# A change to a kernel

A Trainium2 kernel in raw Bass. Each change is traced through the code before it is run; then its result is given, and at the end why.

## The inputs

From the reference program:

~~~python
kernel_name = 'mk_macaron_d1_jaxref_r4_b8b996'
~~~

The reference program's inputs, by name, type and shape:

~~~text
L0_attn_x: float32 [2, 2048, 256]
L0_attn_in_proj_w: float32 [1024, 256]
L0_attn_conv_w: float32 [512, 1, 4]
L0_attn_conv_b: float32 [512]
L0_attn_x_proj_w: float32 [272, 512]
L0_attn_dt_proj_w: float32 [128, 16]
L0_attn_dt_proj_b: float32 [128]
L0_attn_A_log: float32 [128]
L0_attn_D: float32 [512]
L0_attn_C_proj_w: float32 [512, 128]
L0_attn_out_proj_w: float32 [256, 512]
L0_ffn_w_gate: int32 [768, 256]
L0_ffn_w_up: int32 [768, 256]
L0_ffn_w_down: int32 [256, 768]
~~~

## The kernel

This version passes the check below. Parts that the changes do not touch are left out, as marked.

~~~python
from contextlib import ExitStack
import concourse.bass as bass
from concourse import mybir
P = 128
B, L, D = 2, 2048, 256
TILE = 512
NB = TILE // P
STEPS = L // TILE
KD = D // P
HID = 768
HC = HID // P
INNER = 512
# ... lines 13 to 28 left out
LAST = 2 * STEPS
def has(part, h):
    return {"A": -1 <= h <= LAST - 2, "B": 0 <= h <= LAST - 1, "C": 1 <= h <= LAST}[part]
ORDER = (("iz0", "B"), ("ix0", "B"), ("ix1", "B"), ("ix2", "B"), ("turn0", "C"), ("iz1", "B"), ("turn1", "C"),
# ... lines 33 to 39 left out
         ("out10", "B"), ("turn0", "Bnext"), ("turn1", "Bnext"), ("out11", "B"))
FIRST = (("fill", "g0", -1), ("fill", "u0", -1), ("fill", "g1", -1), ("fill", "u1", -1), ("count0", "", -1),
# ... lines 42 to 49 left out
         ("fill", "x0", -1), ("fill", "c0", -1), ("fill", "o0", -1), ("turn0", "Bnext", -1),
         ("turn1", "Bnext", -1), ("gate2", "A", 0), ("ix0", "B", 0), ("up1", "A", 0), ("ix1", "B", 0),
# ... lines 52 to 56 left out
         ("out00", "B", 0), ("out01", "B", 0), ("out10", "B", 0), ("turn0", "Bnext", 0), ("turn1", "Bnext", 0),
# ... lines 58 to 69 left out
def tensor_order(h):
    return [(what, part, h) for what, part in ORDER if has("A" if part == "Bnext" else part, h)]
PARTS = [(w, j) for w in "gud" for j in range(HC // 2)]
FILLS = [part for what, part, h in FIRST if what == "fill"]
def plan():
# ... lines 75 to 80 left out
    for what, part, h in (*FIRST, *middle, *FINAL):
# ... lines 82 to 86 left out
        elif what == "fill":
            last = "w_dve" if part[:-1] in ("i", "x", "t") else "w_act"
            count[last] += 1
            reader[take("ring", part, h)] = (last, count[last])
        elif what[:-1] in ("gate", "up"):
# ... lines 92 to 123 left out
    def before(self, what, part="B"):
# ... lines 125 to 129 left out
def macaron(nc, x, in_w, conv_w, conv_b, xp_w, dt_w, dt_b, a_log, d_skip, c_w, out_w, wg, wu, wd, out):
    with ExitStack() as ctx:
# ... lines 132 to 165 left out
        ST, MV, VE, RS = ({k: sb(f"{name}_{k}", [P, NB, *w]) for k in ("A", "Bnext", "C")}
# ... lines 167 to 187 left out
        A = sb("a", [P, 1])
        NM = sb("nm", [P, 1], I32)
        IA = sb("ia", [P, 1])
# ... lines 191 to 255 left out
        small = sem("small")
        const_ready = sem("const_ready")
        zeroed = sem("zeroed")
        res_done = sem("res_done")
        st_ready, mv_ready, ve_ready, rs_ready = ({k: sem(f"{name}_{k}") for k in ("A", "Bnext", "C")}
# ... lines 261 to 276 left out
        ex_ready, bm_ready = sem("ex_ready"), sem("bm_ready")
# ... lines 278 to 306 left out
                    sp.dma_start(XPRE[g.f][:, :, :], xrows(g.f, g.tile("A"))).then_inc(ld_x[g.f], 16)
# ... lines 308 to 318 left out
                        sp.dma_start(orows(g.f, g.tile("C"))[:, blocks, :], X[g.f][:, blocks, :])\
# ... lines 320 to 325 left out
        def _(pool):
# ... lines 327 to 356 left out
            def half(g):
# ... lines 358 to 381 left out
                if A:
                    root(g, "Bnext", 0)
                    root(g, "Bnext", 1)
            before, start, late, last = Half(-1), Half(0), Half(LAST - 1), Half(LAST)
# ... lines 386 to 393 left out
            root(before, "Bnext", 0)
            root(before, "Bnext", 1)
# ... lines 396 to 398 left out
            root(start, "Bnext", 0)
            root(start, "Bnext", 1)
# ... lines 401 to 411 left out
            root(last, "C", 0)
            root(last, "C", 1)
            hidden_low(last, "C", (0, 1, 2, 3, 4, 5))
        @block.scalar
        def _(act):
# ... lines 417 to 431 left out
            def fill(what):
# ... lines 433 to 438 left out
                elif w == "d":
                    act.wait_ge(const_ready, 1)
# ... lines 441 to 447 left out
                    act.activation(WXH[:, :, :].rearrange("p k n -> p (k n)"), bank[:, :], ACT.Copy).then_inc(w_hi, 1)
                elif w == "t":
                    act.activation(WR[:, :, 0:RANK], bank[:, 0:IC * RANK].rearrange("p (k r) -> p k r", k=IC), ACT.Copy)\
                        .then_inc(w_hi, 1)
                elif w == "c":
                    act.activation(WC[:, :], bank[:, :], ACT.Copy).then_inc(w_act, 1)
                else:
                    act.activation(WO[:, 2 * j:2 * j + 2, :], pair, ACT.Copy).then_inc(w_act, 1)
            def copy_rank():
                act.wait_ge(dt_turned, 1)
                act.activation(WDT[:, :], tp[0][:, 0:N], ACT.Copy).then_inc(dtt_ready, 1)
            def scale_x(n):
                act.wait_ge(xrow_ready, n + 1)
                if n == 0:
                    act.activation(NXS, NX, ACT.Copy, scale=XRS[:, 0:1]).then_inc(x_scaled, 1)
                else:
                    act.activation(XPS, XPD[0:RANK, :], ACT.Copy, scale=XRS[0:RANK, 1:2]).then_inc(rank_scaled, 1)
            def scale_row(c):
                act.wait_ge(rows_ready, 1)
                act.activation(NIS[:, c, :], NI[:, c, :], ACT.Copy, scale=RSC[:, c:c + 1]).then_inc(in_scaled, 1)
            def norm_hi(g, k, halves=range(KD)):
                for kc in halves:
                    act.wait_ge(t_full[kc], g.number("turn", k) + 1)
                    act.activation(XH[g.f][:, kc, :], tp[kc][:, :], ACT.Copy, scale=XS).then_inc(t_hi[kc], 1)
            def split_hi(g, halves):
                for j in halves:
                    act.wait_ge(xn_ready, 2 * g.number("norm", "A") + j + 1)
                    if j == 0:
                        wait(act, turned[0], 16 * g.number("split", "A"))
                    act.activation(XS16[:, 0, 2 * j:2 * j + 2, :], XN[:, 2 * j:2 * j + 2, :], ACT.Copy, scale=XS)\
                        .then_inc(s_hi, 1)
            def gate(g, k, chunks):
                first = HC * NUMBER["ffn", k, g.h]
                for c in chunks:
                    bank, uses = g.bank(f"gate{c}", k)
                    act.wait_ge(q_full[bank], uses)
                    wait(act, h_ready, HC * g.number("ffn", k) + c - 1)
                    act.activation(SG[:, (first + c) % 2, :], q[bank][:, :], ACT.Silu, scale=QUANT / XS)\
                        .then_inc(sg_ready, 1)
            def hidden_high(g, k, chunks):
                first = HC * NUMBER["ffn", k, g.h]
                for c in chunks:
                    act.wait_ge(h_ready, HC * g.number("ffn", k) + c + 1)
                    act.activation(HH[g.f][:, c, :], H[:, (first + c) % 3, :], ACT.Copy).then_inc(hh_ready, 1)
            def conv_begin(g, chunks):
                if g.h == 0:
                    act.wait_ge(const_ready, 2)
                wait(act, yu_half, IC * g.index(-1))
                for m in chunks:
                    bank, uses = g.bank(f"ix{m}")
                    act.wait_ge(q_full[bank], uses)
                    act.activation(XC[g.b][:, m, :], q[bank][:, :], ACT.Identity, bias=CB[:, m:m + 1],
                                   scale=RW3[:, m:m + 1]).then_inc(xc_begun, 1)
            def conv_in(g, chunks):
                wait(act, xi_free, g.index(-1))
                for m in chunks:
                    bank, uses = g.bank(f"ix{m}")
                    act.wait_ge(q_full[bank], uses)
                    act.activation(XI[g.b][:, m, TAPS - 1:TAPS - 1 + TILE], q[bank][:, :], ACT.Copy,
                                   scale=RIV[:, m:m + 1]).then_inc(xi_ready, 1)
            def conv_high(g, chunks):
                for m in chunks:
                    act.wait_ge(conv_step, (TAPS - 1) * (IC * g.index() + m + 1))
                    act.activation(XCH[:, m, :], XC[g.b][:, m, :], ACT.Copy).then_inc(xch_ready, 1)
            def silu_z(g, chunks):
                wait(act, yu_ready, IC * g.index(-1))
                for m in chunks:
                    bank, uses = g.bank(f"iz{m}")
                    act.wait_ge(q_full[bank], uses)
                    act.activation(SZ[g.b][:, m, :], q[bank][:, :], ACT.Silu,
                                   scale=RIV[:, IC + m:IC + m + 1]).then_inc(sz_ready, 1)
            def rank_in(g):
                bank, uses = g.bank("xp0")
                act.wait_ge(q_full[bank], uses)
                wait(act, ssm_step, SSM_STEPS * g.index())
                act.activation(RK[:, :], q[bank][:, :], ACT.Copy).then_inc(rk_ready, 1)
            def softplus_exp(g):
                act.wait_ge(pc_ready, g.index(1))
                act.activation(SP[:, :], SP[:, :], ACT.Exp).then_inc(ep_ready, 1)
            def softplus_log(g):
# ... lines 528 to 535 stand in the diff
            def decay_exp(g):
# ... lines 537 to 542 stand in the diff
            def half(g):
                B, C, A = g.has("B"), g.has("C"), g.has("A")
                ahead, prior = Half(g.h + 1), Half(g.h - 1)
                if B:
                    conv_begin(g, (0,))
                    conv_in(g, (0,))
                    conv_begin(g, (1,))
                    silu_z(g, (0,))
                    conv_in(g, (1,))
                    conv_begin(g, (2,))
                    conv_in(g, (2,))
                    silu_z(g, (1,))
                if C:
                    norm_hi(g, "C", (0, 1))
                if B:
                    silu_z(g, (2,))
                    conv_begin(g, (3,))
                    conv_in(g, (3,))
                if C:
                    gate(g, "C", (0,))
                if B:
                    conv_high(g, (0,))
                if C:
                    gate(g, "C", (1,))
                    hidden_high(g, "C", (0,))
                if B:
                    conv_high(g, (1,))
                if C:
                    hidden_high(g, "C", (1,))
                    gate(g, "C", (2,))
                    hidden_high(g, "C", (2,))
                    gate(g, "C", (3, 4))
                if B:
                    silu_z(g, (3,))
                    conv_high(g, (2,))
                if C:
                    hidden_high(g, "C", (3,))
                if B:
                    conv_high(g, (3,))
                if C:
                    gate(g, "C", (5,))
                    hidden_high(g, "C", (4,))
                if A and g.h > 0:
                    split_hi(g, (0,))
                if C:
                    hidden_high(g, "C", (5,))
                if A and g.h > 0:
# ... lines 590 to 595 stand in the diff
                    decay_relu(g)
                    decay_exp(g)
# ... lines 598 to 606 stand in the diff
                    gate(g, "A", (2,))
                if A and g.h > 0:
                    hidden_high(g, "A", (1,))
                if A:
                    gate(g, "A", (3,))
                    hidden_high(g, "A", (2, 3))
                    gate(g, "A", (4, 5))
                    hidden_high(g, "A", (4, 5))
                    norm_hi(g, "Bnext", (0, 1))
            before, start, late, last = Half(-1), Half(0), Half(LAST - 1), Half(LAST)
            cast("g", 0)
            cast("u", 0)
            fill("g0")
            cast("g", 1)
            cast("u", 1)
            fill("u0")
            cast("g", 2)
            fill("g1")
            fill("u1")
            cast("u", 2)
            fill("g2")
            norm_hi(before, "A", (0,))
            fill("u2")
            norm_hi(before, "A", (1,))
            gate(before, "A", (0, 1))
            hidden_high(before, "A", (0,))
            gate(before, "A", (2,))
            hidden_high(before, "A", (1,))
            gate(before, "A", (3,))
            norm_hi(start, "A", (0,))
            scale_row(0)
            scale_row(1)
            gate(before, "A", (4,))
            scale_row(2)
            norm_hi(start, "A", (1,))
            hidden_high(before, "A", (2,))
            scale_row(3)
            scale_row(4)
            gate(before, "A", (5,))
            fill("d0")
            fill("d1")
            scale_row(5)
            scale_row(6)
            fill("d2")
            scale_row(7)
            fill("i0")
            copy_rank()
            hidden_high(before, "A", (3,))
            fill("i2")
            hidden_high(before, "A", (4, 5))
            fill("i1")
            scale_x(0)
            scale_x(1)
            fill("i3")
            gate(start, "A", (0, 1))
            fill("x0")
            norm_hi(before, "Bnext", (0, 1))
            fill("c0")
            fill("o0")
            gate(start, "A", (2,))
            conv_begin(start, (0,))
            conv_in(start, (0,))
            conv_begin(start, (1,))
            conv_in(start, (1,))
            fill("o1")
            conv_begin(start, (2,))
            conv_in(start, (2,))
            fill("t0")
            conv_high(start, (0,))
            hidden_high(start, "A", (0,))
            conv_begin(start, (3,))
            silu_z(start, (0,))
            conv_in(start, (3,))
            conv_high(start, (1,))
            gate(start, "A", (3,))
            silu_z(start, (1,))
            hidden_high(start, "A", (1,))
# ... lines 684 to 698 stand in the diff
            norm_hi(start, "Bnext", (0, 1))
            for h in range(1, LAST - 1):
                half(Half(h))
            conv_begin(late, (0,))
            conv_in(late, (0,))
            conv_begin(late, (1,))
            silu_z(late, (0,))
            conv_in(late, (1,))
            conv_begin(late, (2,))
            conv_in(late, (2,))
            silu_z(late, (1,))
            norm_hi(late, "C", (0, 1))
            silu_z(late, (2,))
            conv_begin(late, (3,))
            conv_in(late, (3,))
            gate(late, "C", (0,))
            conv_high(late, (0,))
            gate(late, "C", (1,))
            hidden_high(late, "C", (0,))
            conv_high(late, (1,))
            hidden_high(late, "C", (1,))
            gate(late, "C", (2,))
            hidden_high(late, "C", (2,))
            gate(late, "C", (3, 4))
            silu_z(late, (3,))
            conv_high(late, (2,))
            hidden_high(late, "C", (3,))
            conv_high(late, (3,))
# ... lines 727 to 739 stand in the diff
            gate(last, "C", (2,))
            hidden_high(last, "C", (2,))
            gate(last, "C", (3, 4))
            hidden_high(last, "C", (3,))
            gate(last, "C", (5,))
            hidden_high(last, "C", (4, 5))
        @block.vector
        def _(dve):
            dve.memset(CARRY[:, :], 0.0).then_inc(zeroed, 1)
            dve.memset(NSM[:, :], -SMALL)
            dve.memset(ONE[:, :], 1.0).then_inc(zeroed, 1)
            def stats(g, k, blocks):
                if k == "A":
                    dve.wait_ge(ld_x[g.f], 16 * g.tile("A") + 16)
                else:
                    before = g.number("token", "A") if k == "Bnext" else g.number("token", "B", back=1)
                    dve.wait_ge(res_done, 2 * before + 1 + (blocks[-1] > 1))
                src = XPRE[g.f] if k == "A" else X[g.f]
                for b in blocks:
                    ins = dve.bn_stats(ST[k][:, b, :], src[:, b, :])
                    if b % 2:
                        ins.then_inc(st_ready[k], 1)
            def variance(g, k, parts=(0, 1)):
                for part in parts:
                    dve.wait_ge(st_ready[k], 2 * g.turn(k) + part + 1)
                    for b in (2 * part, 2 * part + 1):
                        ins = dve.bn_aggr(MV[k][:, b, :], ST[k][:, b, :])
                    ins.then_inc(mv_ready[k], 1)
                    dve.wait_ge(mv_ready[k], 2 * g.turn(k) + part + 1)
                    blocks = slice(2 * part, 2 * part + 2)
                    dve.tensor_scalar(VE[k][:, blocks], MV[k][:, blocks, 1], EPS, None, ALU.add)\
                        .then_inc(ve_ready[k], 1)
            def normalize(g, k, blocks=range(NB)):
                src = XPRE[g.f] if k == "A" else X[g.f]
                if blocks[0] == 0:
                    if k == "A" and g.h > 0:
                        dve.wait_ge(t_full[KD - 1], g.number("turn", "C", 1))
                    else:
                        wait(dve, t_full[KD - 1], g.number("turn", k))
                    if k == "Bnext" and g.h > 0:
                        dve.wait_ge(s_hi, 2 * g.number("split", "A", 1))
                for b in blocks:
                    if b % 2 == 0:
                        dve.wait_ge(rs_ready[k], 2 * g.turn(k) + b // 2 + 1)
                    ins = dve.tensor_scalar(XN[:, b, :], src[:, b, :], MV[k][:, b, 0:1],
                                            RS[k][:, b:b + 1], ALU.subtract, ALU.mult)
                    if b % 2:
                        ins.then_inc(xn_ready, 1)
            def norm_lo(g, k, halves=range(KD)):
                for kc in halves:
                    dve.wait_ge(t_hi[kc], g.number("turn", k, 1))
                    dve.scalar_tensor_tensor(out=XL[g.f][:, kc, :], in0=tp[kc][:, :], scalar=XS,
                                             in1=XH[g.f][:, kc, :], op0=ALU.mult, op1=ALU.subtract)\
                        .then_inc(t_lo[kc], 1)
            def split_lo(g, halves):
                for j in halves:
                    dve.wait_ge(s_hi, 2 * g.number("split", "A") + j + 1)
                    if j == 0:
                        wait(dve, turned[1], 16 * g.number("split", "A"))
                    dve.scalar_tensor_tensor(out=XS16[:, 1, 2 * j:2 * j + 2, :], in0=XN[:, 2 * j:2 * j + 2, :],
                                             scalar=XS, in1=XS16[:, 0, 2 * j:2 * j + 2, :],
                                             op0=ALU.mult, op1=ALU.subtract).then_inc(s_lo, 1)
            def hidden(g, k, chunks):
                for c in chunks:
                    n = HC * g.number("ffn", k) + c
                    first = HC * NUMBER["ffn", k, g.h] + c
                    bank, uses = g.bank(f"up{c}", k)
                    dve.wait_ge(q_full[bank], uses)
                    dve.wait_ge(sg_ready, n + 1)
                    wait(dve, hl_ready, n - 2)
                    dve.scalar_tensor_tensor(out=H[:, first % 3, :], in0=SG[:, first % 2, :],
                                             scalar=HSM[:, c:c + 1], in1=q[bank][:, :],
                                             op0=ALU.mult, op1=ALU.mult).then_inc(h_ready, 1)
            def residual(g, k, j):
                s = g.b if k == "B" else g.f
                if k == "A":
                    wait(dve, st_y[s], 32 * g.tile("A"))
                dve.wait_ge(d_full[j], g.number("token", k, 1))
                src = XPRE[s] if k == "A" else X[s]
                dve.scalar_tensor_tensor(
# ... lines 820 to 918 left out
            def hidden_scales():
# ... lines 920 to 925 left out
                dve.reciprocal(HSI[:, :], HSC[:, :]).then_inc(const_ready, 1)
# ... lines 927 to 948 left out
            def decay_finish():
# ... lines 950 to 957 left out
                dve.tensor_tensor(IA[:, :], IA[:, :], XRI[:, 0:1], ALU.mult).then_inc(const_ready, 1)
                dve.wait_ge(const_ready, 3)
# ... lines 960 to 974 left out
                                      q[at % RING][:, 0:IC * RANK].rearrange("p (k r) -> p k r", k=IC),
                                      WR[:, :, 0:RANK], ALU.subtract).then_inc(w_dve, 1)
            def conv_bound():
                dve.wait_ge(ld["small"], 80)
                chain(dve.tensor_reduce(XCB[:, :], CW[:, :, :], AX.X, ALU.add, apply_absolute_value=True))
                chain(dve.scalar_tensor_tensor(out=XCB[:, :], in0=XCB[:, :], scalar=float(D), in1=RMX[:, 0:IC],
                                               op0=ALU.mult, op1=ALU.mult))
                chain(dve.tensor_scalar(CBA[:, :], CB[:, :], -1.0, None, ALU.mult))
                chain(dve.tensor_tensor(CBA[:, :], CBA[:, :], CB[:, :], ALU.max))
                chain(dve.tensor_tensor(XCB[:, :], XCB[:, :], CBA[:, :], ALU.add))
                chain(dve.tensor_reduce(XM[:, :], XCB[:, :], AX.X, ALU.max))
                dve.tensor_scalar(XMB, IDN[:, :], 0.0, XM[:, 0:1], ALU.mult, ALU.add).then_inc(xm_ready, 1)
            def conv_scale():
                dve.wait_ge(xm_full, 1)
                chain(dve.tensor_reduce(XSC[:, :], tp[1][:, 0:P], AX.X, ALU.max))
                chain(dve.tensor_scalar(XSC[:, :], XSC[:, :], 1e-12, None, ALU.max))
                chain(dve.reciprocal(XSC[:, :], XSC[:, :]))
                chain(dve.tensor_scalar(XSC[:, :], XSC[:, :], 0.99 * 2.0 ** 15, None, ALU.mult))
                power_of_two(XSC[:, :])
                chain(dve.reciprocal(XM[:, :], XSC[:, :]))
                dve.tensor_scalar(CW[:, :, :], CW[:, :, :], XSC[:, 0:1], None, ALU.mult)
                dve.tensor_scalar(CB[:, :], CB[:, :], XSC[:, 0:1], None, ALU.mult)
                chain(dve.tensor_scalar(DS[:, :], DS[:, :], XM[:, 0:1], None, ALU.mult))
                dve.tensor_tensor(RW3[:, :], CW[:, :, TAPS - 1], RIV[:, 0:IC], ALU.mult).then_inc(const_ready, 1)
            def x_proj_scale(n):
                if n == 0:
                    dve.wait_ge(ld["x"], 16)
                    rows = NX
                else:
                    dve.wait_ge(ld["dt"], 32 * COPIES)
                    rows = XPD
                at, to = (a[:, n:n + 1] for a in (XRM, XRS))
                chain(dve.tensor_reduce(at, rows, AX.X, ALU.max, apply_absolute_value=True))
                chain(dve.tensor_scalar(at, at, 1e-12, None, ALU.max))
                chain(dve.reciprocal(to, at))
                chain(dve.tensor_scalar(to, to, 512.0, None, ALU.mult))
                dve.tensor_scalar(to.bitcast(U32), to.bitcast(U32), 0x7F800000, None, ALU.bitwise_and)\
                    .then_inc(xrow_ready, 1)
                dve.wait_ge(xrow_ready, n + 1)
            def x_proj_unscale():
                for n in range(2):
                    chain(dve.tensor_tensor(XRM[:, n:n + 1], XRS[:, n:n + 1], XSC[:, :], ALU.mult))
                dve.reciprocal(XRI[:, :], XRM[:, :]).then_inc(unscale_ready, 1)
                dve.wait_ge(unscale_ready, 1)
                dve.wait_ge(dtt_ready, 1)
                dve.tensor_scalar(WDT[:, :], WDT[:, :], XRI[:, 1:2], None, ALU.mult).then_inc(wdt_ready, 1)
            flags = {}
            def further_parts(n):
                dve.wait_ge(w_act, HC + n * HC // 2)
                weights = [p for p in PARTS if (p[0] == "d") == n]
                with dve.If(flags[n] > 0):
                    for w, j in weights:
                        n = PARTS.index((w, j))
                        w1, w2, w3 = {"g": (WG, WG2, WG3), "u": (WU, WU2, WU3), "d": (WD, WD2, WD3)}[w]
                        dve.wait_ge(parts_full, n + 1)
                        if w == "d":
                            w1, w2, w3 = (a[:, 2 * j:2 * j + 2, :] for a in (w1, w2, w3))
                            rest = SER[:, :].rearrange("p (k h) -> p k h", k=2)
                            for c in range(2):
                                ins = dve.scalar_tensor_tensor(
                                    out=rest[:, c, :], in0=tp[1][:, D * c:D * (c + 1)],
                                    scalar=HSI[:, 2 * j + c:2 * j + c + 1], in1=w1[:, c, :],
                                    op0=ALU.mult, op1=ALU.subtract)
                        else:
                            w1, w2, w3 = (a[:, :, 2 * P * j:2 * P * (j + 1)] for a in (w1, w2, w3))
                            rest = SER[:, :].rearrange("p (k h) -> p k h", k=KD)
                            ins = dve.tensor_tensor(rest, tp[1][:, :].rearrange("p (k h) -> p k h", k=KD), w1,
                                                    ALU.subtract)
                        ins.then_inc(parts_read, 1)
                        dve.wait_ge(parts_read, n + 1)
                        dve.tensor_copy(w2, rest).then_inc(parts_step, 1)
                        dve.wait_ge(parts_step, 2 * n + 1)
                        dve.tensor_tensor(w3, rest, w2, ALU.subtract).then_inc(parts_step, 1)
                        dve.wait_ge(parts_step, 2 * n + 2)
            def half(g):
                B, C, A = g.has("B"), g.has("C"), g.has("A")
                ahead, prior = Half(g.h + 1), Half(g.h - 1)
                if prior.has("A") and prior.h >= 0:
                    norm_lo(prior, "Bnext", (0, 1))
                if prior.has("B") and prior.h >= 0:
# ... lines 1055 to 1061 stand in the diff
                    normalize(g, "C", (0, 1))
                if B:
                    conv(g, 0, (2,))
                if C:
                    normalize(g, "C", (2,))
                if B:
                    conv(g, 0, (1,))
                if C:
                    normalize(g, "C", (3,))
                if B:
# ... lines 1072 to 1078 stand in the diff
                    normalize(g, "A", (0,))
                if B:
                    conv(g, 1, (1,))
                if A and g.h > 0:
                    normalize(g, "A", (1,))
                if B:
                    conv(g, 1, (0,))
                    conv(g, 2, (2,))
                if C:
                    hidden(g, "C", (0,))
                if B:
                    conv(g, 2, (1,))
                if C:
                    hidden(g, "C", (1,))
                if B:
                    conv(g, 2, (0,))
                if C:
                    hidden(g, "C", (2,))
                if B:
                    conv(g, 3, (2,))
                if C:
                    hidden(g, "C", (3,))
                if B:
                    conv(g, 3, (1, 0))
                if C:
                    hidden(g, "C", (4, 5))
                if A and g.h > 0:
                    normalize(g, "A", (2, 3))
                    split_lo(g, (0,))
                if B:
                    delta_in(g)
                if A and g.h > 0:
                    split_lo(g, (1,))
                if B:
                    delta(g)
                    series(g, (0, 1, 2, 3))
                if A and g.h > 0:
                    hidden(g, "A", (0, 1))
                if B:
                    decay_out(g)
                    input_out(g)
                if A:
                    hidden(g, "A", (2, 3))
                if B:
                    halo(g)
                    scan(g)
                if C:
                    residual(g, "C", 0)
                if A:
                    hidden(g, "A", (4, 5))
                if B:
                    skip_y(g, (0, 1, 2, 3))
                if C:
                    residual(g, "C", 1)
                if A:
                    residual(g, "A", 0)
# ... lines 1135 to 1141 stand in the diff
                if ahead.has("A") and ahead.h > 0:
                    stats(ahead, "A", (0,))
                if B:
                    carry(g)
                if ahead.has("A") and ahead.h > 0:
                    stats(ahead, "A", (1,))
                if ahead.has("C"):
                    stats(ahead, "C", (0, 1))
            before, start, late, last = Half(-1), Half(0), Half(LAST - 1), Half(LAST)
            weight_rows("g", 0)
            weight_rows("u", 0)
            weight_rows("g", 1)
# ... lines 1154 to 1160 stand in the diff
            stats(start, "A", (1,))
            normalize(before, "A", (0, 1, 2, 3))
            stats(start, "A", (2, 3))
            hidden_scales()
# ... lines 1165 to 1171 stand in the diff
            hidden(before, "A", (0,))
            normalize(start, "A", (2, 3))
            hidden(before, "A", (1,))
            row_scales()
            hidden(before, "A", (2, 3))
            conv_bound()
            hidden(before, "A", (4,))
            norm_lo(start, "A", (0, 1))
            over(1)
            hidden(before, "A", (5,))
            conv_scale()
            in_proj_low(0)
            weight_flag(1)
            x_proj_scale(0)
            clear_halo()
            x_proj_scale(1)
            flags[1] = flag_value(1)
            x_proj_unscale()
            in_proj_low(1)
            further_parts(1)
            residual(before, "A", 0)
            in_proj_low(2)
            in_proj_low(3)
# ... lines 1195 to 1201 stand in the diff
            x_proj_low(0)
            norm_lo(before, "Bnext", (0, 1))
            decay_series()
            hidden(start, "A", (1,))
            conv(start, 0, (2, 1, 0))
            conv(start, 1, (2, 1, 0))
            conv(start, 2, (2,))
            x_proj_low(1)
            conv(start, 2, (1, 0))
            conv(start, 3, (2, 1, 0))
            hidden(start, "A", (2,))
            decay_finish()
            delta_in(start)
            stats(Half(1), "A", (0, 1))
            hidden(start, "A", (3,))
            delta(start)
            series(start, (0, 1, 2, 3))
            decay_out(start)
            input_out(start)
            scan(start)
            halo(start)
            hidden(start, "A", (4, 5))
            skip_y(start, (0, 1, 2))
            residual(start, "A", 0)
            skip_y(start, (3,))
# ... lines 1227 to 1233 stand in the diff
            normalize(start, "Bnext", (2, 3))
            stats(Half(1), "C", (0, 1))
            for h in range(1, LAST - 1):
                half(Half(h))
# ... lines 1238 to 1244 stand in the diff
            conv(late, 0, (1,))
            normalize(late, "C", (3,))
            conv(late, 0, (0,))
            conv(late, 1, (2,))
            norm_lo(late, "C", (0, 1))
            conv(late, 1, (1, 0))
            conv(late, 2, (2,))
            hidden(late, "C", (0,))
            conv(late, 2, (1,))
            hidden(late, "C", (1,))
            conv(late, 2, (0,))
            hidden(late, "C", (2,))
            conv(late, 3, (2,))
            hidden(late, "C", (3,))
            conv(late, 3, (1, 0))
            hidden(late, "C", (4, 5))
            delta_in(late)
            delta(late)
            series(late, (0, 1, 2, 3))
            decay_out(late)
            input_out(late)
            halo(late)
            scan(late)
            residual(late, "C", 0)
            skip_y(late, (0, 1, 2, 3))
            residual(late, "C", 1)
            residual(late, "B", 0)
            carry(late)
# ... lines 1273 to 1279 stand in the diff
            residual(last, "C", 0)
            residual(last, "C", 1)
        @block.tensor
        def _(pe):
            pe.wait_ge(idn_ready, 1)
            def turn(dst, src, ident=None):
                return pe.transpose(dst, src, IDN[:, :] if ident is None else ident)
            readers = {"sg": sg_ready, "h": h_ready, "bm": bm_ready, "rk": rk_ready, "pc": pc_ready, "ix": xi_ready,
                       "iz": sz_ready, "cp": yu_half, "w_act": w_act, "w_dve": w_dve}
            def turn_weights(bank, w, j):
                for n in range(4):
                    a, b = n // 2, n % 2
                    src = {"g": lambda: NG[:, 2 * j + b, P * a:P * (a + 1)],
                           "u": lambda: NU[:, 2 * j + b, P * a:P * (a + 1)],
                           "d": lambda: ND[:, b, P * (2 * j + a):P * (2 * j + a + 1)],
                           "i": lambda: NIS[:, 4 * (j % 2) + n, P * (j // 2):P * (j // 2 + 1)],
                           "x": lambda: NXS[:, P * n:P * (n + 1)],
                           "t": lambda: XPS[:, P * n:P * (n + 1)],
                           "c": lambda: NC[:, n, :],
                           "o": lambda: NO[:, b, P * (2 * j + a):P * (2 * j + a + 1)]}[w]()
                    if w == "t":
                        ins = turn(bank[:, RANK * n:RANK * (n + 1)], src, IDN[0:RANK, 0:RANK])
                    else:
                        ins = turn(bank[:, P * n:P * (n + 1)], src)
                return ins
            def fill(what):
                w, j = what[:-1], int(what[-1])
                loaded = {"d": (cast_d, 1), "i": (in_scaled, IC * (j % 2 + 1)), "x": (x_scaled, 1),
                          "t": (rank_scaled, 1), "c": (ld["c"], 16), "o": (ld["o"], 16),
                          "g": (cast_g, j + 1), "u": (cast_u, j + 1)}
                pe.wait_ge(*loaded[w])
                at = NUMBER["ring", what, -1]
                if at >= RING:
                    who, count = READER[at - RING]
                    pe.wait_ge(readers[who], count)
                turn_weights(q[at % RING], w, j).then_inc(q_full[at % RING], 1)
            def turn_rank():
                pe.wait_ge(ld["dt"], 32 * COPIES)
                pe.wait_ge(t_lo[0], 2)
                turn(tp[0][:, 0:N], DTN).then_inc(dt_turned, 1)
            def bound():
                pe.wait_ge(t_lo[1], 2)
                pe.wait_ge(xm_ready, 1)
                pe.matmul(tp[1][:, 0:P], XMB, IDN[:, :], start=True, stop=True).then_inc(xm_full, 1)
            def count_over(n):
                pe.wait_ge(over_ready, 2 * n + 1)
                pe.matmul(dp[0][0:1, GUD[n]], ONE[:, 0:1], OVER[:, GUD[n]], start=True, stop=True)\
                    .then_inc(over_full, 1)
            def flag_value(n):
                pe.wait_ge(flag_ready, n + 1)
                return pe.value_load(FLAG[0:1, n:n + 1], min_val=0, max_val=2 ** 20)
            def further_parts(flag, weights):
                pe.wait_ge(t_lo[1], 2 if weights[0][0] == "d" else 1)
                with pe.If(flag > 0):
                    if weights[0][0] == "d":
                        pe.wait_ge(const_ready, 2)
                    for w, j in weights:
                        n = PARTS.index((w, j))
                        if n:
                            pe.wait_ge(parts_read, n)
                        turn_weights(tp[1], w, j).then_inc(parts_full, 1)
                    pe.wait_ge(parts_step, 2 * PARTS.index(weights[-1]) + 2)
            def turn_norm(g, k, part):
                if part == 0:
                    if k == "Bnext" and g.h < 0:
                        pe.wait_ge(dtt_ready, 1)
                    for kc in range(KD):
                        wait(pe, t_lo[kc], g.number("turn", k))
                pe.wait_ge(xn_ready, 2 * g.number("norm", k) + part + 1)
                for b in (2 * part, 2 * part + 1):
                    for kc in range(KD):
                        ins = turn(tp[kc][:, P * b:P * (b + 1)], XN[:, b, P * kc:P * (kc + 1)])
                        if b == NB - 1:
                            ins.then_inc(t_full[kc], 1)
            def split_waits(g, k, low, back=0):
                n = g.number("turn", k, 1, back)
                return {kc: (t_hi[kc], n) for kc in range(KD)} | {low + kc: (t_lo[kc], n) for kc in range(KD)}
            def accumulate(out, terms, more=(), over=None, waits={}):
                for at, (w, a) in enumerate(terms):
                    if at in waits:
# ... lines 1360 to 1383 left out
            def in_proj(g, what):
                z, m = what[1] == "z", int(what[-1])
                col = slice(INNER * z + P * m, INNER * z + P * (m + 1))
                product(g, what, "B",
                        [(w[:, kc, col], part[g.b][:, kc, :])
                         for w, part in ((WIH, XH), (WIL, XH), (WIH, XL)) for kc in range(KD)],
                        waits=split_waits(g, "Bnext", 2 * KD, back=1) if m == 0 else {})
# ... lines 1391 to 1433 left out
            def do(what, part, h):
# ... lines 1435 to 1450 left out
                elif what[:-1] in ("gate", "up"):
# ... lines 1452 to 1495 left out
~~~

## The check

Each version is built for the chip and then run in the instruction-level simulator with its race detector on. The run must end, and the outputs must be finite and agree with the reference within bounds. A version can fail by a data race, a semaphore race, a deadlock, NaN or inf, wrong values, a read of memory that it has not written, or a refusal by the build. The simulator fills memory that was never written with NaN and refuses most reads of bytes that still belong to an earlier tile.

## Change 1, to the kernel above

~~~diff
--- before.py
+++ after.py
@@ -528,8 +528,6 @@
                 act.wait_ge(ep_ready, g.index(1))
                 act.activation(SP[:, :], SP[:, :], ACT.Ln, bias=ONE[:, 0:1]).then_inc(sp_ready, 1)
             def decay_relu(g):
-                if g.h == 0:
-                    act.wait_ge(const_ready, 3)
                 act.wait_ge(ssm_step, SSM_STEPS * g.index() + 1)
                 act.activation(EX[:, :], DL[:, :], ACT.Relu, bias=NSM[:, 0:1], scale=NA[:, 0:1])\
                     .then_inc(ex_ready, 1)
@@ -537,6 +535,8 @@
                 act.wait_ge(ex_ready, 2 * g.index() + 1)
                 act.activation(EX[:, :], EX[:, :], ACT.Exp, scale=-1.0).then_inc(ex_ready, 1)
             def input_in(g):
+                if g.h == 0:
+                    act.wait_ge(const_ready, 3)
                 bank, uses = g.bank("xp1")
                 act.wait_ge(q_full[bank], uses)
                 act.activation(BM[:, :], q[bank][:, :], ACT.Copy, scale=IA[:, 0:1]).then_inc(bm_ready, 1)
@@ -590,6 +590,7 @@
                     split_hi(g, (1,))
                 if B:
                     rank_in(g)
+                    input_in(g)
                     act.preload_act_table_set("natural_log_exp_and_others")
                     softplus_exp(g)
                     softplus_log(g)
@@ -598,9 +599,6 @@
                     table(ACT.Silu, 4)
                 if A and g.h > 0:
                     gate(g, "A", (0,))
-                if B:
-                    input_in(g)
-                if A and g.h > 0:
                     hidden_high(g, "A", (0,))
                     gate(g, "A", (1,))
                 if A:
@@ -684,15 +682,14 @@
             conv_high(start, (2, 3))
             silu_z(start, (2,))
             rank_in(start)
+            input_in(start)
             act.preload_act_table_set("natural_log_exp_and_others")
             softplus_exp(start)
             softplus_log(start)
             decay_relu(start)
             decay_exp(start)
             table(ACT.Silu, 4)
-            gate(start, "A", (4,))
-            input_in(start)
-            gate(start, "A", (5,))
+            gate(start, "A", (4, 5))
             hidden_high(start, "A", (2, 3))
             silu_z(start, (3,))
             hidden_high(start, "A", (4, 5))
@@ -727,13 +724,13 @@
             gate(late, "C", (5,))
             hidden_high(late, "C", (4, 5))
             rank_in(late)
+            input_in(late)
             act.preload_act_table_set("natural_log_exp_and_others")
             softplus_exp(late)
             softplus_log(late)
             decay_relu(late)
             decay_exp(late)
             table(ACT.Silu, 4)
-            input_in(late)
             norm_hi(last, "C", (0, 1))
             gate(last, "C", (0, 1))
             hidden_high(last, "C", (0, 1))
@@ -1055,7 +1052,7 @@
                     residual(prior, "B", 1)
                 if C:
                     stats(g, "C", (2, 3))
-                    variance(g, "C")
+                    variance(g, "C", (0, 1))
                 if A and g.h > 0:
                     stats(g, "A", (2, 3))
                 if C:
@@ -1072,7 +1069,7 @@
                     conv(g, 0, (0,))
                     conv(g, 1, (2,))
                 if A and g.h > 0:
-                    variance(g, "A")
+                    variance(g, "A", (0, 1))
                 if C:
                     norm_lo(g, "C", (0, 1))
                 if A and g.h > 0:
@@ -1135,7 +1132,7 @@
                     stats(g, "Bnext", (0,))
                     residual(g, "A", 1)
                     stats(g, "Bnext", (1, 2, 3))
-                    variance(g, "Bnext")
+                    variance(g, "Bnext", (0, 1))
                     normalize(g, "Bnext", (0, 1, 2, 3))
                 if B:
                     residual(g, "B", 0)
@@ -1154,7 +1151,7 @@
             weight_rows("u", 1)
             stats(before, "A", (0, 1, 2, 3))
             weight_rows("g", 2)
-            variance(before, "A")
+            variance(before, "A", (0, 1))
             weight_rows("u", 2)
             stats(start, "A", (0,))
             over(0)
@@ -1165,7 +1162,7 @@
             weight_flag(0)
             norm_lo(before, "A", (0, 1))
             flags[0] = flag_value(0)
-            variance(start, "A")
+            variance(start, "A", (0, 1))
             further_parts(0)
             weight_rows("d", 0)
             normalize(start, "A", (0, 1))
@@ -1195,7 +1192,7 @@
             stats(before, "Bnext", (0, 1))
             residual(before, "A", 1)
             stats(before, "Bnext", (2, 3))
-            variance(before, "Bnext")
+            variance(before, "Bnext", (0, 1))
             hidden(start, "A", (0,))
             normalize(before, "Bnext", (0, 1, 2, 3))
             decay_rate()
@@ -1227,7 +1224,7 @@
             stats(start, "Bnext", (0, 1))
             residual(start, "A", 1)
             stats(start, "Bnext", (2, 3))
-            variance(start, "Bnext")
+            variance(start, "Bnext", (0, 1))
             carry(start)
             normalize(start, "Bnext", (0, 1))
             residual(start, "B", 0)
@@ -1238,7 +1235,7 @@
             norm_lo(Half(6), "Bnext", (0, 1))
             residual(Half(6), "B", 1)
             stats(late, "C", (2, 3))
-            variance(late, "C")
+            variance(late, "C", (0, 1))
             normalize(late, "C", (0, 1))
             conv(late, 0, (2,))
             normalize(late, "C", (2,))
@@ -1273,7 +1270,7 @@
             stats(last, "C", (0, 1))
             residual(late, "B", 1)
             stats(last, "C", (2, 3))
-            variance(last, "C")
+            variance(last, "C", (0, 1))
             normalize(last, "C", (0, 1, 2, 3))
             norm_lo(last, "C", (0, 1))
             hidden(last, "C", (0, 1, 2, 3, 4, 5))
~~~

### Trace

1. The hunks, in the diff's order.
 - `decay_relu`: loses `if g.h == 0: act.wait_ge(const_ready, 3)`. It touches EX, DL, NSM, NA.
 - `input_in`: gains the same wait. It touches BM, IA, the `xp1` bank, `bm_ready`.
 - ScalarE `half`: `input_in(g)` moves from after `gate(g, "A", (0,))` to just after `rank_in(g)`, and two `if A and g.h > 0` blocks merge.
 - ScalarE start sequence: `input_in(start)` moves from between gates 4 and 5 to just after `rank_in(start)`, and the gates become `(4, 5)`.
 - ScalarE `late`: `input_in(late)` moves from after `table(ACT.Silu, 4)` to just after `rank_in(late)`.
 - VectorE: every `variance(g, k)` becomes `variance(g, k, (0, 1))`: C, A and Bnext in `half`, and the prologue, late and last calls.

2. The `variance` hunks. The signature is `def variance(g, k, parts=(0, 1))`, and the loop is `for part in parts`. The explicit tuple equals the default, so `st_ready`, `mv_ready` and `ve_ready` receive the same waits and increments. This closes at once.

3. The `const_ready` wait. Can ScalarE now read NA or IA before VectorE has written them? The only half with `g.h == 0` is `start`. Its new ScalarE order is `rank_in`, `input_in` (waits `const_ready` 3), the table preload, `softplus_exp`, `softplus_log`, `decay_relu`. The wait stands earlier in the same in-order queue than `decay_relu`, so NA keeps its cover. IA is written by `dve.tensor_tensor(IA[:, :], IA[:, :], XRI[:, 0:1], ALU.mult).then_inc(const_ready, 1)`, the line followed by `dve.wait_ge(const_ready, 3)`, so value 3 means that IA is final. Halves from 1 on come later in the queue. NSM and ONE are untouched. The reads are covered.

4. Can the earlier `const_ready` wait deadlock? ScalarE now stops at value 3 before `softplus_exp(start)`. On VectorE, `decay_finish()` stands after `conv(start, 3, (2, 1, 0))` and `hidden(start, "A", (2,))`, and before `delta_in(start)`.
 - The convolutions need `conv_begin`/`conv_in` of chunks 0 to 3. All are issued on ScalarE before `rank_in(start)`.
 - `hidden(start, "A", (2,))` needs `sg_ready` of gate 2 and a low part of chunk 0. `gate(start, "A", (2,))` and `hidden_high(start, "A", (0,))` precede `rank_in`.
 - Part of `decay_finish` is left out. Could it need the softplus result? `softplus_exp` waits `pc_ready` at `g.index(1)`; that name belongs to the drain of the delta product, which VectorE performs in `delta_in`, behind `decay_finish`. A dependence of `decay_finish` on softplus would have stalled the passing order too.
 So nothing between the old and the new place of the wait is required for the increment.

5. The waits inside the moved `input_in`: `bank, uses = g.bank("xp1")` and `act.wait_ge(q_full[bank], uses)`. What must TensorE finish first? The xp products read the high part of the convolution, whose copies `conv_high` are all queued before `rank_in` in `start`, in `half` and in `late`. The delta product needs `rk_ready`, raised by `rank_in`, which still precedes `input_in`. So if the delta product stands ahead of `xp1` on TensorE, its input is available.

6. Could VectorE hold `xp1` back through softplus? In `half` it runs `hidden(g, "C", (4, 5))`, `normalize`, `split_lo(g, (0,))`, `delta_in(g)`, `split_lo(g, (1,))`, then `delta(g)`. Only from `delta` on would it need the log result. If an A gate stands before `xp1` on TensorE, its transposed operands need both `split_lo` parts. Both are issued before `delta`, and both `split_hi` parts precede `rank_in` on ScalarE. That chain does not run through softplus.

7. The ring of q banks. A TensorE fill waits for the reader of the bank's previous use, for example `pe.wait_ge(readers[who], count)`. Does `xp1`, or a TensorE item ahead of it, reuse the bank of an A gate that ScalarE now drains after `input_in`? In `start` that would be gate 4; in a middle half, gate 0. Such a reuse would close a cycle: `input_in` waits for `xp1`, `xp1` for `sg_ready`, and the gate sits behind `input_in`. The rows of ORDER and FIRST around `xp1`, and RING itself, are left out, so the distance cannot be counted. A gate ahead of `xp1` alone is harmless, because it merely leaves its bank full; only a reuse one whole ring later is fatal. Similarly, `up0`'s reader `h_ready` comes from `hidden(g, "A", (0, 1))` after `series`. No printed line shows either reuse. In `late` no gate was crossed at all: the C gates end before `rank_in(late)`, and softplus and decay were crossed. This suspicion is neither shown nor fully closed.

8. Write after read on BM. The old place followed `decay_relu`'s wait `ssm_step >= SSM_STEPS * g.index() + 1`. The new place has only `wait(act, ssm_step, SSM_STEPS * g.index())` in `rank_in`. At index 1 that is all of one half's steps, at index 4 four halves' worth. Could a late VectorE reader of BM from the previous half, `input_out` say, remain? ScalarE has also passed `conv_high(g, (3,))`, which waits for `conv_step` at `(TAPS - 1) * (IC * g.index() + 4)`. Those increments come from VectorE's `conv(g, 3, ...)`, issued after the previous half's `input_out`, `scan`, `skip_y` and `carry`. The Trainium skill describes the VectorE queue as strict FIFO, with a start waiting for the pipeline to empty unless an instruction is not held. The semaphore of the later conv, together with the full `ssm_step` count, puts the previous half's VectorE reads behind. For index 0 there is no previous half's `input_out`.

9. Other memory. EX is still written after the +1 wait. BM and EX have separate names. BM keeps its single write and single `bm_ready` increment per half, so `input_out` counts the same. Correction to a possible worry about order of `bm_ready` against `ex_ready`: these are distinct semaphores, so raising `bm_ready` earlier satisfies only its own wait, with the right data in BM.

10. Activation tables. `input_in` uses Copy with a pointer scale, legal on ScalarE from PSUM. It now runs before `act.preload_act_table_set("natural_log_exp_and_others")`. The Trainium skill, page "ScalarE: Activation LUTs", states that cheap functions such as copy are in every set, so the Silu set serves it. The gates still follow `table(ACT.Silu, 4)`.

11. The merged gates. `gate(start, "A", (4, 5))` drains chunks 4 and 5 in the same order as before. The loop waits `h_ready` at `HC * n + c - 1`: chunk 5 needs four results of this group (chunks 0 to 3), and `hidden(start, "A", (3,))` comes before `delta(start)`. In `half`, the merged block keeps gate 0, `hidden_high` 0, gate 1; `hidden(g, "A", (0, 1))` precedes `input_out`, so gate 1 depends on nothing behind it.

12. Weighing. Data order and values hold on the printed lines, and the constant wait only moves earlier in one queue. The one live risk is a deadlock through the ring in step 7, whose deciding rows are absent. The riskiest access is the earlier BM write, closed by `rank_in`'s `ssm_step` wait and `conv_high`'s `conv_step` wait. The forecast is a pass, with deadlock as the alternative.

Verdict before the run: it passes the check (chance of passing: 72 in 100).

### Result

The version passed the check. It also gave the right result on a Trainium2 chip.

## Why change 1 passed

A near version failed with a data race:

~~~text
RaceCondition: Single-core race (core 0)
READ(ia) without proper synchronization with prior op WRITE(ia) which is DVE instruction #160, but this READ is only synchronized with DVE instructions through #152.
Prior Instruction I-2147 : DVE TensorTensor wait:S[small]>=54 out=[dt.float32@ia_set:[[1, 128], [1, 1]]] in=[dt.float32@ia_set:[[1, 128], [1, 1]], dt.float32@xri_set:[[2, 128], [1, 1]]] op=AluOpType.mult  update:S[const_ready]++1
Current Instruction I-793 : ACT Activation wait:S[q_full3]>=12 out=[dt.float32@bm_set:[[512, 128], [1, 512]]] in=[dt.float32@q3_set:[[512, 128], [1, 512]], 0, dt.float32@ia_set:[[1, 128], [1, 1]], 0] func=ActivationFunctionType.Copy  update:S[bm_ready]++1
~~~

From that version to this one:

~~~diff
--- before.py
+++ after.py
@@ -529,6 +529,4 @@
                 act.activation(SP[:, :], SP[:, :], ACT.Ln, bias=ONE[:, 0:1]).then_inc(sp_ready, 1)
             def decay_relu(g):
-                if g.h == 0:
-                    act.wait_ge(const_ready, 3)
                 act.wait_ge(ssm_step, SSM_STEPS * g.index() + 1)
                 act.activation(EX[:, :], DL[:, :], ACT.Relu, bias=NSM[:, 0:1], scale=NA[:, 0:1])\
@@ -538,4 +536,6 @@
                 act.activation(EX[:, :], EX[:, :], ACT.Exp, scale=-1.0).then_inc(ex_ready, 1)
             def input_in(g):
+                if g.h == 0:
+                    act.wait_ge(const_ready, 3)
                 bank, uses = g.bank("xp1")
                 act.wait_ge(q_full[bank], uses)
~~~

The riskiest place is the first read of IA. Change 1 moves `input_in(start)` ahead of `decay_relu(start)`, and `input_in` reads IA through `scale=IA[:, 0:1]`. Before the change, `decay_relu` came first on ScalarE and its `act.wait_ge(const_ready, 3)` covered both NA and the later IA read.

The near version left the wait in `decay_relu`, so the moved read ran before it. The message names the pair: the DVE TensorTensor I-2147, which writes `ia_set` and raises `const_ready`, and the ACT Activation I-793, which reads it after `wait:S[q_full3]>=12`. ScalarE was synchronized with DVE only through #152, while the write is #160. The bank wait orders the matmul result, not IA.

This version puts `if g.h == 0: act.wait_ge(const_ready, 3)` at the head of `input_in`. The write carries `.then_inc(const_ready, 1)`, and VectorE itself then runs `dve.wait_ge(const_ready, 3)`, so the third count includes it. `decay_relu(start)` follows in the same ScalarE program, so its NA read stays behind the wait.

The deciding rule, from the message and the code, is that a read on another engine needs a wait that shows its writer complete. The earlier wait causes no hang: the run ended. The `variance` hunks repeat the default `(0, 1)`.

The trace in hindsight. The forecast was right. Step 3 decided it: it names the IA write, its increment and the moved wait. Step 7 left a deadlock through the ring open because rows of ORDER and FIRST and RING are left out; the pass settles that for this build. Step 4 rested partly on the left-out body of `decay_finish` and inferred `pc_ready`'s role from its name. Step 4 is also false where it says that `hidden(start, "A", (2,))` needs a low part of chunk 0: its `wait(dve, hl_ready, n - 2)` with `c` equal to 2 asks only for the low parts of earlier groups, and chunk 3 is the first to need chunk 0's. The order it concluded still holds. Step 6 relied on unseen TensorE order. Step 8 took the placement of `conv_step` and `ssm_step` increments from left-out lines.

Step 12 is false where it says "The riskiest access is the earlier BM write": the near version shows the riskiest access was the IA read, closed by `const_ready` at 3. Step 3 had already closed that read correctly.

To carry over. When an instruction is moved ahead of another on one engine's queue, check whether its operands were covered only by a one-time wait inside the instruction it now precedes, and that this wait moves with the first reader.
